# Masked mean of item embeddings projected to item logits plus bias

A Trainium2 kernel in raw Bass, and a series of changes to it. Each change is traced through the code, then its result is given.

The vector engine turns ids into `keys`, takes the eight largest per user each round, and hands their row numbers to `pool`, which gathers `rows` that the vector engine weights by `keep` and adds into `acc`. The 512 users go in two passes of two 128-user tiles; each mean is transposed by PE and split into `user_hi` and `user_lo`. For 5 steps of 5 chunks of 500 columns, `sp` loads `w_raw`, `act` and the vector engine split it into `w_hi` and `w_lo`, and PE sums bias and products in five PSUM banks, each used twice a step. `act` copies each bank into its `out_sb` slot and stores it. Semaphores alone order the engines; `out_copied[b]` starts at 1 and `out_stored[b]` at 16, so the first use of a bank passes its waits.

## The reference

~~~python
import numpy as np
import jax
import jax.numpy as jnp
def _softmax(x, axis=-1):
    return jax.nn.softmax(x, axis=axis)
def _gelu(x):
    return jax.nn.gelu(x, approximate=True)
def _silu(x):
    return jax.nn.silu(x)
def _sigmoid(x):
    return jax.nn.sigmoid(x)
def _layernorm(x, axis=-1, eps=1e-05):
    m = jnp.mean(x, axis=axis, keepdims=True)
    v = jnp.var(x, axis=axis, keepdims=True)
    return (x - m) / jnp.sqrt(v + eps)
def _scatter_add(tgt, idx, src, axis=0):
    return tgt.at[idx].add(src)
def _segment_sum(src, seg, n):
    return jax.ops.segment_sum(src, seg, n)
kernel_name = 'mk_rec_standalone_d1_rec_r8_f2e3e9'
def setup_inputs(seed: int=0):
    np.random.seed(seed)
    _w = jnp.asarray
    def _rec_inputs():
        import jax
        import jax.numpy as jnp
        _rk = jax.random.key(seed)
        r_sequence_ids = jax.random.randint(jax.random.fold_in(_rk, 1), (512, 200), 35, 109962, jnp.int32)
        return r_sequence_ids
    r_sequence_ids = _rec_inputs()
    def _L0_rec_setup():
        import jax, jax.numpy as jnp
        import numpy as np
        N_ITEMS = 12500
        HIDDEN = 512
        BATCH = 64
        SEQ = 200
        key = jax.random.key(seed)
        k1, k2, k3 = jax.random.split(key, 3)
        sequence_ids = jax.random.randint(k1, (BATCH, SEQ), 0, 13750, dtype=jnp.int64 if jax.config.jax_enable_x64 else jnp.int32)
        emb_table = jax.random.normal(k2, (N_ITEMS, HIDDEN), dtype=jnp.float32) * 0.02
        proj_w = jax.random.normal(k3, (HIDDEN, N_ITEMS), dtype=jnp.float32) * 0.02
        proj_b = jnp.zeros((N_ITEMS,), dtype=jnp.float32)
        return {'sequence_ids': sequence_ids, 'emb_table': emb_table, 'proj_w': proj_w, 'proj_b': proj_b}
    _L0_rec_all = _L0_rec_setup()
    _L0_rec_in = {k: v for k, v in _L0_rec_all.items() if k in ('emb_table', 'proj_w', 'proj_b')}
    del _L0_rec_all
    return {'r_sequence_ids': r_sequence_ids, 'L0_rec_emb_table': _L0_rec_in['emb_table'], 'L0_rec_proj_w': _L0_rec_in['proj_w'], 'L0_rec_proj_b': _L0_rec_in['proj_b']}
def reference(r_sequence_ids, L0_rec_emb_table, L0_rec_proj_w, L0_rec_proj_b):
    import jax
    import jax.numpy as jnp
    def _L0_rec_ref(sequence_ids, emb_table, proj_w, proj_b):
        import jax, jax.numpy as jnp
        import numpy as np
        N_ITEMS = 12500
        HIDDEN = 512
        BATCH = 64
        SEQ = 200
        valid = sequence_ids < emb_table.shape[0]
        safe_ids = jnp.where(valid, sequence_ids, 0)
        seq_emb = emb_table[safe_ids]
        seq_emb = seq_emb * valid[..., None].astype(seq_emb.dtype)
        denom = jnp.maximum(valid.sum(axis=1, keepdims=True).astype(seq_emb.dtype), 1.0)
        user_repr = seq_emb.sum(axis=1) / denom
        logits = user_repr @ proj_w + proj_b
        return logits
    y = _L0_rec_ref(r_sequence_ids, L0_rec_emb_table, L0_rec_proj_w, L0_rec_proj_b)
    return y
_drawn_inputs = setup_inputs
def setup_inputs(seed=0):
    import zlib
    import numpy as np
    out = dict(_drawn_inputs(seed))
    spreads = {'L0_rec_proj_b': (0.0, 0.1)}
    factors = {'L0_rec_emb_table': 2.919, 'L0_rec_proj_w': 2.915}
    for name, (base, spread) in spreads.items():
        noise = np.random.default_rng([zlib.crc32(name.encode()), seed]).standard_normal(out[name].shape)
        drawn = base * np.exp(spread * noise) if base else spread * noise
        out[name] = jnp.asarray(drawn.astype(out[name].dtype))
    for name, factor in factors.items():
        out[name] = (out[name] * factor).astype(out[name].dtype)
    return out
~~~

## The kernel

This version passes the check below.

~~~python
from contextlib import ExitStack
import concourse.bass as bass
from concourse import mybir
ALU = mybir.AluOpType
ACT = mybir.ActivationFunctionType
AX = mybir.AxisListType
F32 = mybir.dt.float32
F32R = mybir.dt.float32r
I32 = mybir.dt.int32
U32 = mybir.dt.uint32
P = 128
TILES_PER_PASS = 2
SLOTS = 8
GROUP = 4
RING = 5
LOW = 32
def build_program(nc, ids_dram, table_dram, weight_dram, bias_dram, out_dram):
    users, seq = ids_dram.shape
    items, hidden = table_dram.shape
    tiles = users // P
    passes = tiles // TILES_PER_PASS
    depth = hidden // P
    chunk = items // (RING * RING)
    steps = items // (chunk * RING)
    rows_out = TILES_PER_PASS * P
    assert chunk * RING * steps == items and chunk <= 512 and chunk % 2 == 0 and passes == 2
    with ExitStack() as ctx:
        def sb(name, shape, dt):
            return ctx.enter_context(nc.sbuf_tensor(name, shape, dt))
        def ps(name, shape):
            return ctx.enter_context(nc.psum_tensor(name, shape, F32))
        def sem(name):
            return ctx.enter_context(nc.semaphore(name))
        ids = sb("ids", [P, tiles, seq], I32)
        keys = sb("keys", [P, tiles, seq], F32)
        top = sb("top", [P, passes, TILES_PER_PASS, SLOTS], F32)
        pick = sb("pick", [P, passes, TILES_PER_PASS, SLOTS], I32)
        keep = sb("keep", [P, passes, TILES_PER_PASS, SLOTS], F32)
        first = sb("first", [P, passes, TILES_PER_PASS, SLOTS], F32)
        count = sb("count", [P, tiles], F32)
        denom = sb("denom", [P, tiles], F32)
        share = sb("share", [P, tiles], F32)
        most = sb("most", [1, passes], F32)
        most_up = sb("most_up", [1, passes], I32)
        rounds = sb("rounds", [1, passes], I32)
        valid = ids[:, :, :].bitcast(F32)
        rows = sb("rows", [P, TILES_PER_PASS, SLOTS, hidden], F32)
        acc = sb("acc", [P, TILES_PER_PASS, 2, hidden], F32)
        user_hi = sb("user_hi", [P, passes, TILES_PER_PASS, depth, P], F32R)
        user_lo = sb("user_lo", [P, passes, TILES_PER_PASS, depth, P], F32R)
        w_raw = sb("w_raw", [P, RING, depth, chunk], F32)
        w_hi = sb("w_hi", [P, RING, depth, chunk], F32R)
        w_lo = sb("w_lo", [P, RING, depth, chunk], F32R)
        out_sb = sb("out_sb", [P, RING, chunk], F32)
        bias_parts = sb("bias_parts", [P, steps, chunk], F32R)
        bias_raw = out_sb[:, :, :].rearrange("p a n -> p (a n)").rearrange("p (a n) -> p a n", n=chunk)
        pick_row = sb("pick_row", [P, RING, P], F32R)
        ramp = acc[:, 0, :, :].rearrange("p a n -> p (a n)")[:, 0:RING * P].bitcast(I32)
        pick_low = acc[:, 1, :, :].rearrange("p a n -> p (a n)")[:, 0:RING * P]
        ramp_sq = acc[:, 1, :, :].rearrange("p a n -> p (a n)")[:, RING * P:RING * P + P].bitcast(I32)
        ident = sb("ident", [P, P], F32)
        out_ps = [ps(f"out_ps{b}", [P, chunk]) for b in range(RING)]
        user_ps = [ps(f"user_ps{t}", [P, depth, P]) for t in range(TILES_PER_PASS)]
        count_ps = ps("count_ps", [P, tiles * P])
        ids_landed = sem("ids_landed")
        bias_landed = sem("bias_landed")
        ramps_made = sem("ramps_made")
        keys_made = sem("keys_made")
        counted = sem("counted")
        count_steps = sem("count_steps")
        bias_cleared = sem("bias_cleared")
        pick_row_steps = sem("pick_row_steps")
        ident_made = sem("ident_made")
        bias_rounded = sem("bias_rounded")
        counts_turned = sem("counts_turned")
        rounds_ready = sem("rounds_ready")
        sorted_steps = [sem(f"sorted_steps{p}") for p in range(passes)]
        picks_ready = [[[sem(f"picks_ready{p}_{t}_{g}") for g in range(2)] for t in range(2)] for p in range(passes)]
        row_landed = [[[sem(f"row_landed{p}_{t}_{k}") for k in range(SLOTS)] for t in range(2)] for p in range(passes)]
        groups_started = sem("groups_started")
        rows_added = [sem(f"rows_added{p}") for p in range(passes)]
        mean_steps = [sem(f"mean_steps{p}") for p in range(passes)]
        mean_turned = [[sem(f"mean_turned{p}_{t}") for t in range(2)] for p in range(passes)]
        user_hi_ready = [[sem(f"user_hi_ready{p}_{t}") for t in range(2)] for p in range(passes)]
        user_lo_ready = [[sem(f"user_lo_ready{p}_{t}") for t in range(2)] for p in range(passes)]
        w_landed = [sem(f"w_landed{j}") for j in range(RING)]
        w_hi_ready = [sem(f"w_hi_ready{j}") for j in range(RING)]
        w_lo_ready = [sem(f"w_lo_ready{j}") for j in range(RING)]
        out_summed = [sem(f"out_summed{b}") for b in range(RING)]
        out_copied = [sem(f"out_copied{b}") for b in range(RING)]
        out_stored = [sem(f"out_stored{b}") for b in range(RING)]
        w_view = weight_dram.rearrange("(k p) n -> p k n", p=P)
        bias_view = bias_dram.rearrange("(i j n) -> j i n", j=RING, n=chunk)
        block = ctx.enter_context(nc.Block())
        def place(j, t):
            n = TILES_PER_PASS * j + t
            return n % RING, n // RING
        @block.sync
        def _(sp):
            sp.dma_start(ids[:, :, :], ids_dram.rearrange("(t p) s -> p t s", p=P)).then_inc(ids_landed, 16)
            sp.dma_start(bias_raw[0:RING], bias_view).then_inc(bias_landed, 16)
            sp.dma_start(bias_raw[LOW:LOW + RING], bias_view).then_inc(bias_landed, 16)
            for j in range(RING):
                sp.dma_start(w_raw[:, j], w_view[:, :, j * chunk:(j + 1) * chunk]).then_inc(w_landed[j], 16)
            for p in range(passes):
                with sp.Fori(0 if p else 1, steps) as i:
                    for j in range(RING):
                        sp.wait_ge(w_hi_ready[j], i + p * steps)
                        sp.wait_ge(w_lo_ready[j], i + p * steps)
                        sp.dma_start(w_raw[:, j], w_view[:, :, bass.ds(i * (RING * chunk) + j * chunk, chunk)]
                                     ).then_inc(w_landed[j], 16)
        @block.gpsimd
        def _(pool):
            pool.iota(ramp.rearrange("p (j m) -> p j m", m=P), [[-1, RING], [0, P]], base=0,
                      channel_multiplier=1).then_inc(ramps_made, 1)
            pool.iota(ramp_sq, [[-1, P]], base=0, channel_multiplier=1).then_inc(ramps_made, 1)
            def gather_group(p, r, t, g):
                pool.wait_ge(picks_ready[p][t][g], r + 1)
                pool.sem_inc(groups_started, 1)
                for k in range(g * GROUP, (g + 1) * GROUP):
                    pool.indirect_dma_start(
                        rows[:, t, k, :], None, table_dram,
                        bass.IndirectOffsetOnAxis(pick[:, p, t, k:k + 1].bitcast(U32), 0),
                        bounds_check=items - 1, oob_is_err=False).then_inc(row_landed[p][t][k], 16)
            def gather_round(p, r):
                for g in range(2):
                    for t in range(TILES_PER_PASS):
                        gather_group(p, r, t, g)
            gather_round(0, 0)
            pool.wait_ge(rounds_ready, 1)
            rounds_of = [pool.value_load(rounds[0:1, p:p + 1], min_val=2, max_val=seq // SLOTS)
                         for p in range(passes)]
            with pool.Fori(1, rounds_of[0]) as r:
                gather_round(0, r)
            pool.wait_ge(mean_steps[0], 1)
            gather_round(1, 0)
            with pool.Fori(1, steps) as r:
                gather_round(1, r)
            with pool.If(rounds_of[1] > steps):
                with pool.Fori(steps, rounds_of[1]) as r:
                    gather_round(1, r)
        @block.tensor
        def _(pe):
            pe.wait_ge(counted, 2)
            pe.wait_ge(ident_made, 1)
            for t in range(tiles):
                mm = pe.matmul(count_ps[0:1, t * P:(t + 1) * P], count[:, t:t + 1], ident[:, :],
                               start=True, stop=True)
            mm.then_inc(counts_turned, 1)
            for p in range(passes):
                for t in range(TILES_PER_PASS):
                    pe.wait_ge(mean_steps[p], 4)
                    for k in range(depth):
                        mm = pe.transpose(user_ps[t][:, k, :], acc[:, t, 0, k * P:(k + 1) * P], ident[:, :])
                    mm.then_inc(mean_turned[p][t], 1)
                if p == 0:
                    pe.wait_ge(bias_rounded, 3)
                    pe.wait_ge(pick_row_steps, 2)
                for t in range(TILES_PER_PASS):
                    pe.wait_ge(user_hi_ready[p][t], 1)
                    pe.wait_ge(user_lo_ready[p][t], 1)
                with pe.Fori(0, steps) as i:
                    for j in range(RING):
                        pe.wait_ge(w_hi_ready[j], i + p * steps + 1)
                        pe.wait_ge(w_lo_ready[j], i + p * steps + 1)
                        for t in range(TILES_PER_PASS):
                            b, before = place(j, t)
                            pe.wait_ge(out_copied[b], 2 * i + 2 * p * steps + before + 1)
                            pe.matmul(out_ps[b][:, :], pick_row[:, j, :],
                                      bias_parts[:, :, :].rearrange("p i n -> p (i n)")[:, bass.ds(i * chunk, chunk)],
                                      start=True, stop=False)
                            for k in range(depth):
                                hi, lo = user_hi[:, p, t, k, :], user_lo[:, p, t, k, :]
                                pe.matmul(out_ps[b][:, :], hi, w_hi[:, j, k, :], start=False, stop=False)
                                pe.matmul(out_ps[b][:, :], hi, w_lo[:, j, k, :], start=False, stop=False)
                                mm = pe.matmul(out_ps[b][:, :], lo, w_hi[:, j, k, :],
                                               start=False, stop=(k == depth - 1))
                            mm.then_inc(out_summed[b], 1)
        @block.scalar
        def _(act):
            for b in range(RING):
                act.sem_inc(out_copied[b], 1)
                act.sem_inc(out_stored[b], 16)
            act.wait_ge(bias_cleared, 1)
            act.wait_ge(bias_landed, 32)
            for lo in (0, LOW):
                act.activation(bias_parts[lo:lo + RING], bias_raw[lo:lo + RING], ACT.Copy).then_inc(bias_rounded, 1)
            def take_high(m, j):
                act.wait_ge(w_landed[j], 16 * m + 16)
                if not (isinstance(m, int) and m == 0):
                    b, before = place(j, TILES_PER_PASS - 1)
                    act.wait_ge(out_summed[b], 2 * m - 1 + before)
                act.activation(w_hi[:, j], w_raw[:, j], ACT.Copy).then_inc(w_hi_ready[j], 1)
            def put_out(p, i, j):
                m = i + p * steps
                for t in range(TILES_PER_PASS):
                    b, before = place(j, t)
                    act.wait_ge(out_summed[b], 2 * m + before + 1)
                    act.wait_ge(out_stored[b], 32 * m + 16 * before + 16)
                    act.activation(out_sb[:, b, :], out_ps[b][:, :], ACT.Copy).then_inc(out_copied[b], 1)
                for t in range(TILES_PER_PASS):
                    b, before = place(j, t)
                    act.wait_ge(out_copied[b], 2 * m + before + 2)
                    act.dma_start(out_dram[p * rows_out + t * P:p * rows_out + (t + 1) * P,
                                           bass.ds(i * (RING * chunk) + j * chunk, chunk)],
                                  out_sb[:, b, :]).then_inc(out_stored[b], 16)
            for j in range(RING):
                take_high(0, j)
            act.wait_ge(bias_rounded, 3)
            for p in range(passes):
                for t in range(TILES_PER_PASS):
                    act.wait_ge(mean_turned[p][t], 1)
                    act.activation(user_hi[:, p, t], user_ps[t][:, :, :], ACT.Copy).then_inc(user_hi_ready[p][t], 1)
                with act.Fori(0, steps - 1) as i:
                    for j in range(RING):
                        take_high(i + p * steps + 1, j)
                        put_out(p, i, j)
                for j in range(RING):
                    if p < passes - 1:
                        take_high((p + 1) * steps, j)
                    put_out(p, steps - 1, j)
            for b in range(RING):
                act.wait_ge(out_stored[b], 32 * passes * steps + 16)
        @block.vector
        def _(dve):
            taken = [[0], [0]]
            def step(p, ins):
                taken[p][0] += 1
                ins.then_inc(sorted_steps[p], 1)
            def settled(p, base=0):
                dve.wait_ge(sorted_steps[p], base + taken[p][0])
            def refill(p, t, g, base=0, source=None):
                s = slice(g * GROUP, (g + 1) * GROUP)
                tile = keys[:, p * TILES_PER_PASS + t, :]
                dve.tensor_scalar(pick[:, p, t, s], top[:, p, t, s] if source is None else source, -1.0, float(items),
                                  ALU.mult, ALU.add).then_inc(picks_ready[p][t][g], 1)
                if g == 1:
                    step(p, dve.match_replace(tile, top[:, p, t, :], tile, 0.0))
                if g == 1 and source is None:
                    settled(p, base)
                    step(p, dve.tensor_scalar(keep[:, p, t, s], pick[:, p, t, s], float(items), None, ALU.is_lt))
                else:
                    step(p, dve.tensor_scalar(keep[:, p, t, s], top[:, p, t, s], 0.0, None, ALU.is_gt))
                if g == 1 and source is not None:
                    settled(p, base)
                if g == 1:
                    step(p, dve.max(top[:, p, t, :], tile))
            ROUND_STEPS = 8
            def first_picks(p):
                for t in range(TILES_PER_PASS):
                    step(p, dve.max(top[:, p, t, :], keys[:, p * TILES_PER_PASS + t, :]))
                for t in range(TILES_PER_PASS):
                    settled(p)
                    step(p, dve.tensor_scalar(first[:, p, t, :], top[:, p, t, :], 1.0, None, ALU.max))
                    settled(p)
                    for g in range(2):
                        refill(p, t, g, source=first[:, p, t, g * GROUP:(g + 1) * GROUP])
            def add_group(p, r, t, g):
                added = 2 * SLOTS * r + g * TILES_PER_PASS * GROUP + t * GROUP
                settled(p, r * ROUND_STEPS)
                for k in range(g * GROUP, (g + 1) * GROUP):
                    row, weight, total = rows[:, t, k, :], keep[:, p, t, k:k + 1], acc[:, t, k % 2, :]
                    dve.wait_ge(row_landed[p][t][k], 16 * r + 16)
                    if isinstance(r, int) and r == 0 and k < 2:
                        dve.tensor_scalar(total, row, weight, None, ALU.mult).then_inc(rows_added[p], 1)
                    else:
                        dve.wait_ge(rows_added[p], added - 1)
                        dve.scalar_tensor_tensor(out=total, in0=row, scalar=weight, in1=total,
                                                 op0=ALU.mult, op1=ALU.add).then_inc(rows_added[p], 1)
                    added = added + 1
                dve.wait_ge(rows_added[p], added)
                refill(p, t, g, r * ROUND_STEPS)
            def add_round(p, r):
                for g in range(2):
                    for t in range(TILES_PER_PASS):
                        add_group(p, r, t, g)
            def loop_round(p, r):
                at = taken[p][0]
                add_round(p, r)
                taken[p][0] = at
            def take_low(m, j):
                dve.wait_ge(w_hi_ready[j], m + 1)
                dve.tensor_tensor(w_lo[:, j], w_raw[:, j], w_hi[:, j].bitcast(F32), ALU.subtract
                                  ).then_inc(w_lo_ready[j], 1)
            def mean_of(p):
                for t in range(TILES_PER_PASS):
                    dve.tensor_tensor(acc[:, t, 0, :], acc[:, t, 0, :], acc[:, t, 1, :], ALU.add
                                      ).then_inc(mean_steps[p], 1)
                for t in range(TILES_PER_PASS):
                    dve.wait_ge(mean_steps[p], t + 1)
                    dve.tensor_scalar(acc[:, t, 0, :], acc[:, t, 0, :],
                                      share[:, p * TILES_PER_PASS + t:p * TILES_PER_PASS + t + 1], None, ALU.mult
                                      ).then_inc(mean_steps[p], 1)
                for t in range(TILES_PER_PASS):
                    dve.wait_ge(user_hi_ready[p][t], 1)
                    dve.tensor_tensor(user_lo[:, p, t], user_ps[t][:, :, :], user_hi[:, p, t].bitcast(F32), ALU.subtract
                                      ).then_inc(user_lo_ready[p][t], 1)
            dve.wait_ge(ids_landed, 16)
            dve.tensor_scalar(keys[:, :, :], ids[:, :, :], -1.0, float(items), ALU.mult, ALU.add).then_inc(keys_made, 1)
            dve.wait_ge(keys_made, 1)
            dve.tensor_scalar(valid, keys[:, :, :], 0.0, None, ALU.is_gt).then_inc(counted, 1)
            first_picks(0)
            dve.wait_ge(counted, 1)
            dve.tensor_reduce(count[:, :], valid, AX.X, ALU.add).then_inc(counted, 1)
            dve.wait_ge(ramps_made, 2)
            dve.tensor_scalar(ident[:, :], ramp_sq, 0.0, None, ALU.is_equal).then_inc(ident_made, 1)
            first_picks(1)
            dve.tensor_scalar(denom[:, :], count[:, :], 1.0, None, ALU.max).then_inc(count_steps, 1)
            dve.wait_ge(count_steps, 1)
            dve.reciprocal(share[:, :], denom[:, :]).then_inc(count_steps, 1)
            dve.wait_ge(counts_turned, 1)
            dve.tensor_reduce(most[:, :], count_ps[0:1, :].rearrange("o (p u) -> o p u", p=passes), AX.X, ALU.max
                              ).then_inc(count_steps, 1)
            dve.wait_ge(count_steps, 3)
            for p, least in enumerate((2, steps)):
                dve.tensor_scalar(most_up[:, p:p + 1], most[:, p:p + 1], float(least * SLOTS), float(SLOTS - 1),
                                  ALU.max, ALU.add).then_inc(count_steps, 1)
            dve.wait_ge(count_steps, 5)
            dve.tensor_scalar(rounds[:, :], most_up[:, :], SLOTS.bit_length() - 1, None, ALU.logical_shift_right
                              ).then_inc(rounds_ready, 1)
            dve.memset(bias_parts[:, :, :].bitcast(F32), 0.0).then_inc(bias_cleared, 1)
            dve.tensor_scalar(pick_low, ramp, float(LOW), None, ALU.is_equal).then_inc(pick_row_steps, 1)
            dve.wait_ge(pick_row_steps, 1)
            dve.scalar_tensor_tensor(out=pick_row[:, :, :].rearrange("p j m -> p (j m)"), in0=ramp, scalar=0.0,
                                     in1=pick_low, op0=ALU.is_equal, op1=ALU.add).then_inc(pick_row_steps, 1)
            dve.wait_ge(pick_row_steps, 2)
            add_round(0, 0)
            dve.wait_ge(bias_rounded, 2)
            low = slice(LOW, LOW + RING)
            dve.tensor_tensor(bias_parts[low], bias_raw[low], bias_parts[low].bitcast(F32), ALU.subtract
                              ).then_inc(bias_rounded, 1)
            for j in range(2):
                take_low(0, j)
            dve.wait_ge(rounds_ready, 1)
            rounds_of = [dve.value_load(rounds[0:1, p:p + 1], min_val=2, max_val=seq // SLOTS)
                         for p in range(passes)]
            taken[0][0] -= ROUND_STEPS
            with dve.Fori(1, rounds_of[0]) as r:
                loop_round(0, r)
            mean_of(0)
            for j in range(2, RING):
                take_low(0, j)
            def step_of_pass(p, i, last=False):
                at = taken[1][0]
                for j in range(RING):
                    if not last:
                        take_low(i + p * steps + 1, j)
                    if p == 0 and j > 0:
                        add_group(1, i, (j - 1) % 2, (j - 1) // 2)
                taken[1][0] = at
            dve.wait_ge(mean_turned[0][1], 1)
            for j in range(RING):
                take_low(1, j)
                if j > 0:
                    add_group(1, 0, (j - 1) % 2, (j - 1) // 2)
            taken[1][0] -= ROUND_STEPS
            with dve.Fori(1, steps) as i:
                step_of_pass(0, i)
            with dve.If(rounds_of[1] > steps):
                with dve.Fori(steps, rounds_of[1]) as r:
                    loop_round(1, r)
            mean_of(1)
            with dve.Fori(0, steps - 1) as i:
                step_of_pass(1, i)
def kernel(r_sequence_ids, L0_rec_emb_table, L0_rec_proj_w, L0_rec_proj_b):
    import numpy as np
    import concourse.bacc as bacc
    from concourse.bass_utils import run_bass_kernel_spmd
    given = {"ids": r_sequence_ids, "table": L0_rec_emb_table, "weight": L0_rec_proj_w, "bias": L0_rec_proj_b}
    arrays = {f"{name}_dram": np.ascontiguousarray(a) for name, a in given.items()}
    nc = bacc.Bacc("TRN2", target_bir_lowering=False, num_devices=1)
    args = [nc.dram_tensor(name, a.shape, mybir.dt.from_np(a.dtype), kind="ExternalInput").ap()
            for name, a in arrays.items()]
    shape = (arrays["ids_dram"].shape[0], arrays["weight_dram"].shape[1])
    out = nc.dram_tensor("logits_dram", shape, F32, kind="ExternalOutput").ap()
    build_program(nc, *args, out)
    result = run_bass_kernel_spmd(nc, [arrays], core_ids=[0])
    return result.results[0]["logits_dram"]
~~~

## The check

Each version is built for the chip and then run in the instruction-level simulator with its race detector on. The run must end, and the outputs must be finite and agree with the reference within bounds. A version can fail by a data race (a PSUM bank conflict among them), a semaphore race, a deadlock, NaN or inf, wrong values, a read of memory that it has not written, or a refusal by the build. The simulator fills memory that was never written with NaN and refuses most reads of bytes that still belong to an earlier tile.

## Change 1, to the kernel above

~~~diff
--- before.py
+++ after.py
@@ -132,7 +132,7 @@
                          for p in range(passes)]
             with pool.Fori(1, rounds_of[0]) as r:
                 gather_round(0, r)
-            pool.wait_ge(mean_steps[0], 1)
+            pool.wait_ge(rows_added[0], rounds_of[0] * (2 * SLOTS))
             gather_round(1, 0)
             with pool.Fori(1, steps) as r:
                 gather_round(1, r)
~~~

This change makes `pool` wait for `rows_added[0]` to reach sixteen per round, instead of for `mean_steps[0]`, before it gathers for the second pass. Two things are to be checked: whether `rounds_of[0] * (2 * SLOTS)` equals the increments the first pass gives `rows_added[0]`, and whether that count implies every first-pass read of `rows` has finished before `gather_round(1, 0)` overwrites it.

The first pass enters `add_group` from `add_round(0, 0)` and from `dve.Fori(1, rounds_of[0])`, which makes `rounds_of[0]` rounds. One `add_round` visits 2 groups on 2 tiles, and each visit issues 4 instructions carrying `.then_inc(rows_added[p], 1)`. That is 16 per round, the value of `2 * SLOTS`. Pool and the vector engine load the same `rounds[0:1, p:p + 1]`, so the target is reached, and only by the last increment.

Each of those instructions is the `tensor_scalar` or `scalar_tensor_tensor` that takes `rows[:, t, k, :]` as input, and its increment fires on completion. The full count means that every first-pass read of `rows` is over. It covers the first-pass gathers too, since each read follows a wait on `row_landed[p][t][k]` for `16 * r + 16`. The second pass's indices are guarded by `picks_ready[1][t][g]`, which `gather_group` waits for. `mean_of(0)`, which can now overlap the new gathers, works on `acc`, `share` and the user tiles, not on `rows`.

Verdict: it passes the check.

Result: the version passed the check.

## Change 2, to the kernel above

~~~diff
--- before.py
+++ after.py
@@ -100,10 +100,8 @@
             sp.dma_start(ids[:, :, :], ids_dram.rearrange("(t p) s -> p t s", p=P)).then_inc(ids_landed, 16)
             sp.dma_start(bias_raw[0:RING], bias_view).then_inc(bias_landed, 16)
             sp.dma_start(bias_raw[LOW:LOW + RING], bias_view).then_inc(bias_landed, 16)
-            for j in range(RING):
-                sp.dma_start(w_raw[:, j], w_view[:, :, j * chunk:(j + 1) * chunk]).then_inc(w_landed[j], 16)
             for p in range(passes):
-                with sp.Fori(0 if p else 1, steps) as i:
+                with sp.Fori(0, steps) as i:
                     for j in range(RING):
                         sp.wait_ge(w_hi_ready[j], i + p * steps)
                         sp.wait_ge(w_lo_ready[j], i + p * steps)
~~~

This change removes the separate first loads of `w_raw` and starts the first pass's `sp` loop at zero, so the loop issues them. Two things are to be checked: whether the waits on `w_hi_ready[j]` and `w_lo_ready[j]` let the first iteration through with no prior increment, and whether `w_landed[j]` still counts one load per step in the order `take_high` expects.

In the first iteration `i` and `p` are 0, so `sp.wait_ge(w_hi_ready[j], i + p * steps)` and the matching wait on `w_lo_ready[j]` ask for 0, which needs no increment. The five loads go out into slots that hold nothing yet. From `i` = 1 the two waits ask for one `take_high` and one `take_low` per earlier load, so both readers of `w_raw[:, j]` are done before it is overwritten.

The column start `i * (RING * chunk) + j * chunk` is `j * 500` at `i` = 0, the slice of the removed lines. Each slot then receives loads `m` = `i + p * steps` = 0 to 9 in that order, 16 per load, and `take_high(m, j)` waits for `16 * m + 16`, which is load `m` complete. A later load cannot fill that count early: load `m` is issued only once `w_hi_ready[j]` is `m`, and that increment follows a wait on `w_landed[j]` for `16 * m`. One load per slot is in flight.

Verdict: it passes the check.

Result: the version passed the check.

## Change 3, on top of change 2

~~~diff
--- before.py
+++ after.py
@@ -163,7 +163,7 @@
                         pe.wait_ge(w_lo_ready[j], i + p * steps + 1)
                         for t in range(TILES_PER_PASS):
                             b, before = place(j, t)
-                            pe.wait_ge(out_copied[b], 2 * i + 2 * p * steps + before + 1)
+                            pe.wait_ge(out_copied[b], 2 * i + 2 * p * steps + before)
                             pe.matmul(out_ps[b][:, :], pick_row[:, j, :],
                                       bias_parts[:, :, :].rearrange("p i n -> p (i n)")[:, bass.ds(i * chunk, chunk)],
                                       start=True, stop=False)
@@ -194,7 +194,7 @@
                 for t in range(TILES_PER_PASS):
                     b, before = place(j, t)
                     act.wait_ge(out_summed[b], 2 * m + before + 1)
-                    act.wait_ge(out_stored[b], 32 * m + 16 * before + 16)
+                    act.wait_ge(out_stored[b], 32 * m + 16 * before)
                     act.activation(out_sb[:, b, :], out_ps[b][:, :], ACT.Copy).then_inc(out_copied[b], 1)
                 for t in range(TILES_PER_PASS):
                     b, before = place(j, t)
~~~

This change lowers the tensor engine's wait on `out_copied[b]` by one and the wait on `out_stored[b]` before the copy into `out_sb` by 16, keeping the starting increments. Two things are to be checked: whether the previous copy out of `out_ps[b]` has finished before the `start=True` matmul overwrites it, and whether the previous store from `out_sb[:, b, :]` has landed before that slot is rewritten.

Bank 0 serves `n` = 0 (`j` = 0, `t` = 0) and `n` = 5 (`j` = 2, `t` = 1). `act.sem_inc(out_copied[b], 1)` puts `out_copied[0]` at 1 before any copy, and the copy of `n` = 0 lifts it to 2. In the first step PE now waits for 0 at `n` = 0 and for 1 at `n` = 5, so the second wait is met without that copy. PE's other waits at `j` = 2 ask `out_copied[4]` for 0, and `w_hi_ready[2]` and `w_lo_ready[2]` for 1, which `take_high(0, 2)` and `take_low(0, 2)` give independently of it. The `start=True` matmul can write `out_ps[0]` while `act` reads it. The Trainium skill, "PSUM — Partial Sum Buffer", states that the hardware does not arbitrate such a pair and that the read mostly gets wrong data.

The `out_stored[b]` wait is a second fault: the starting 16 meets the 16 asked at `n` = 5, so `out_sb[:, 0, :]` can be rewritten under its first store. That copy needs `out_summed[0]` at 2, given by these same matmuls, so the bank conflict is met first.

Verdict: it fails with a data race.

Result: the version failed with a data race.

~~~text
PsumBankConflict: PSUM bank conflict (core 0): PE WRITE(out_ps0) and the earlier Activation READ(out_ps0) both use PSUM bank 0, partitions 0-31, and nothing orders them: the earlier instruction is Activation instruction #11 and engine PE is only synchronized with Activation instructions through #9. Two engines may not access one 2048-byte PSUM bank within the same 32-partition quadrant at the same time, reads included and whether or not their bytes overlap (here partitions 0-127 on Activation and 0-127 on PE): the bank is one single-ported RAM per partition and the hardware does not arbitrate. On trn2 the NEFF runs to completion and NRT reports TRAINIUM_NC_ERROR_TYPE_PSUM_COLLISION (NRT_EXEC_COMPLETED_WITH_ERR, code 1004), a colliding read can return corrupted data and a colliding Activation or DVE write is mostly dropped; measured for every pairing of a PE write, an Activation read or write and a DVE read or write in one block, clean across quadrants and across banks. Order the two with a semaphore wait, or put them on different banks. (neuron-cc's scheduler fences such pairs, in a pass concourse does not run; Tile serializes the accesses to each PSUM bank.)
[cut]
~~~

## Change 4, to the kernel above

~~~diff
--- before.py
+++ after.py
@@ -282,7 +282,8 @@
                 dve.wait_ge(w_hi_ready[j], m + 1)
                 dve.tensor_tensor(w_lo[:, j], w_raw[:, j], w_hi[:, j].bitcast(F32), ALU.subtract
                                   ).then_inc(w_lo_ready[j], 1)
-            def mean_of(p):
+            def mean_of(p, total_rows):
+                dve.wait_ge(rows_added[p], total_rows)
                 for t in range(TILES_PER_PASS):
                     dve.tensor_tensor(acc[:, t, 0, :], acc[:, t, 0, :], acc[:, t, 1, :], ALU.add
                                       ).then_inc(mean_steps[p], 1)
@@ -298,8 +299,8 @@
             dve.wait_ge(ids_landed, 16)
             dve.tensor_scalar(keys[:, :, :], ids[:, :, :], -1.0, float(items), ALU.mult, ALU.add).then_inc(keys_made, 1)
             dve.wait_ge(keys_made, 1)
+            first_picks(0)
             dve.tensor_scalar(valid, keys[:, :, :], 0.0, None, ALU.is_gt).then_inc(counted, 1)
-            first_picks(0)
             dve.wait_ge(counted, 1)
             dve.tensor_reduce(count[:, :], valid, AX.X, ALU.add).then_inc(counted, 1)
             dve.wait_ge(ramps_made, 2)
@@ -337,7 +338,7 @@
             taken[0][0] -= ROUND_STEPS
             with dve.Fori(1, rounds_of[0]) as r:
                 loop_round(0, r)
-            mean_of(0)
+            mean_of(0, rounds_of[0] * (2 * SLOTS))
             for j in range(2, RING):
                 take_low(0, j)
             def step_of_pass(p, i, last=False):
@@ -359,7 +360,7 @@
             with dve.If(rounds_of[1] > steps):
                 with dve.Fori(steps, rounds_of[1]) as r:
                     loop_round(1, r)
-            mean_of(1)
+            mean_of(1, rounds_of[1] * (2 * SLOTS))
             with dve.Fori(0, steps - 1) as i:
                 step_of_pass(1, i)
 def kernel(r_sequence_ids, L0_rec_emb_table, L0_rec_proj_w, L0_rec_proj_b):
~~~

This change moves `first_picks(0)` ahead of the instruction that computes `valid` from `keys`, and makes `mean_of` wait for a total on `rows_added[p]`. Two things are to be checked: whether `keys` still holds every user's original values when `valid` is computed from it, and whether `rounds_of[p] * (2 * SLOTS)` equals the increments `rows_added[p]` receives in each pass.

`first_picks(0)` calls `refill` with `g` = 1 for each tile, and that branch runs `dve.match_replace(tile, top[:, p, t, :], tile, 0.0)` on `tile = keys[:, p * TILES_PER_PASS + t, :]`. It zeroes the eight largest keys of every user in tiles 0 and 1, users 0 to 255. `settled(p, base)` waits for that write, and only afterwards does `dve.tensor_scalar` set `valid` by `ALU.is_gt` against 0.0, so those eight score 0.

A user with 20 valid ids gets `count` 12. The eight picks taken before the zeroing are still gathered and added under `keep`, so even with all 20 rows summed, `share` is 1/12 where 1/20 is due. `most` is lowered too, which can cut `rounds_of[0]` and lose rows. Tiles 2 and 3 are untouched, as `first_picks(1)` still follows.

On `rows_added[p]`, each round gives 2 × 2 × 4 = 16 increments, and loops and target use the same `rounds_of[p]`, so the wait is met. The run ends with first-pass means scaled wrongly.

Verdict: it gives wrong values.

Result: the version gave wrong values.

~~~text
output 0 (512, 12500): relative error 8.479e-02 (under 2e-2 is asked for); farthest at (95, 4518): 0.37970656156539917 for 0.12520059943199158
~~~

## Change 5, to the kernel above

~~~diff
--- before.py
+++ after.py
@@ -200,7 +200,7 @@
                     act.activation(out_sb[:, b, :], out_ps[b][:, :], ACT.Copy).then_inc(out_copied[b], 1)
                 for t in range(TILES_PER_PASS):
                     b, before = place(j, t)
-                    act.wait_ge(out_copied[b], 2 * m + before + 2)
+                    act.wait_ge(out_copied[b], 2 * m + before + 1)
                     act.dma_start(out_dram[p * rows_out + t * P:p * rows_out + (t + 1) * P,
                                            bass.ds(i * (RING * chunk) + j * chunk, chunk)],
                                   out_sb[:, b, :]).then_inc(out_stored[b], 16)
@@ -220,7 +220,7 @@
                         take_high((p + 1) * steps, j)
                     put_out(p, steps - 1, j)
             for b in range(RING):
-                act.wait_ge(out_stored[b], 32 * passes * steps + 16)
+                act.wait_ge(out_stored[b], 32 * passes * steps)
         @block.vector
         def _(dve):
             taken = [[0], [0]]
~~~

This change lowers by one the wait on `out_copied[b]` before each output store and by 16 the closing wait on `out_stored[b]`, keeping the starting increments of both. Two things are to be checked: whether the copy into `out_sb[:, b, :]` has completed before the `dma_start` that reads it, and whether the closing wait covers the last store from each slot.

`act.sem_inc(out_copied[b], 1)` puts `out_copied[0]` at 1 before any output exists. In `put_out(0, 0, 0)` slot 0 has `m` = 0 and `before` = 0, so the wait ahead of its store is now for 1, while the copy into `out_sb[:, 0, :]` would lift the count to 2. The waits of the `t` = 1 copy in between count PE's sums and slot 1's stores. Copy and `dma_start` share the `act` stream, but the Trainium skill, "PSUM — Partial Sum Buffer", states that the sequencer waits for earlier instructions to be dispatched, not to complete. So the copy is dispatched, the wait passes on the starting increment, and the DMA can read slot 0 while the copy is still writing it.

The closing wait is a second fault. A slot makes 20 stores of 16 on top of the starting 16, 336 in all, and 320 is reached with the last store still outstanding. That line comes after every store, so the unordered read at the first store is met first.

Verdict: it fails with a data race.

Result: the version failed with a data race.

~~~text
RaceCondition: Single-core race (core 0)
READ(out_sb) without proper synchronization with prior op WRITE(out_sb) which is Activation instruction #11, but this READ is only synchronized with Activation instructions through #9. The current op is SDMA packets on HWDGE queue of Activation (qActDynamicHW) engines 0,1,2,3,4,5,6,7,8,9,10,11,12,13,14,15 (#0 on engine 0).
Prior Instruction I-919 : ACT Activation wait:S[out_stored0]>=R[Activation_tmp_916] out=[dt.float32@out_sb_set:[[2500, 128], [1, 500]]] in=[dt.float32@out_ps0_set:[[500, 128], [1, 500]], 0, 1, 0] func=ActivationFunctionType.Copy  update:S[out_copied0]++1
[cut]
~~~

## Change 6, to the kernel above

~~~diff
--- before.py
+++ after.py
@@ -196,11 +196,11 @@
                 for t in range(TILES_PER_PASS):
                     b, before = place(j, t)
                     act.wait_ge(out_summed[b], 2 * m + before + 1)
-                    act.wait_ge(out_stored[b], 32 * m + 16 * before + 16)
+                    act.wait_ge(out_stored[b], 32 * m + 16 * before)
                     act.activation(out_sb[:, b, :], out_ps[b][:, :], ACT.Copy).then_inc(out_copied[b], 1)
                 for t in range(TILES_PER_PASS):
                     b, before = place(j, t)
-                    act.wait_ge(out_copied[b], 2 * m + before + 2)
+                    act.wait_ge(out_copied[b], 2 * m + before + 1)
                     act.dma_start(out_dram[p * rows_out + t * P:p * rows_out + (t + 1) * P,
                                            bass.ds(i * (RING * chunk) + j * chunk, chunk)],
                                   out_sb[:, b, :]).then_inc(out_stored[b], 16)
~~~

This change lowers two waits in `put_out`, the one on `out_stored[b]` by 16 and the one on `out_copied[b]` by one, keeping the starting increments of both. Two things are to be checked: whether the slot's previous store has landed before the copy rewrites `out_sb[:, b, :]`, and whether that copy has completed before the `dma_start` that reads the slot.

Slot 0 serves `n` = 0 (`j` = 0, `t` = 0) and `n` = 5 (`j` = 2, `t` = 1), and `out_stored[0]` starts at 16. In the first step the copy of `n` = 0 waits for 0 and has no earlier store to respect. The copy of `n` = 5 waits for 16, which the starting increment meets, while the landed store of `n` = 0 would show 32. That copy can rewrite the slot under a store, which is one fault, first reached at `j` = 2.

The store of `n` = 0 comes earlier, at `j` = 0. `out_copied[0]` starts at 1, the copy of `n` = 0 lifts it to 2, and the wait before the `dma_start` now asks for `2 * 0 + 0 + 1` = 1. It passes without the copy. Standing behind the copy on the `act` stream does not make the DMA wait for its completion, and the `t` = 1 copy's waits concern bank 1. The first store can therefore read `out_sb[:, 0, :]` while it is being written, before any slot is reused.

Verdict: it fails with a data race.

Result: the version failed with a data race.

~~~text
RaceCondition: Single-core race (core 0)
READ(out_sb) without proper synchronization with prior op WRITE(out_sb) which is Activation instruction #11, but this READ is only synchronized with Activation instructions through #9. The current op is SDMA packets on HWDGE queue of Activation (qActDynamicHW) engines 0,1,2,3,4,5,6,7,8,9,10,11,12,13,14,15 (#0 on engine 0).
Prior Instruction I-917 : ACT Activation wait:S[out_stored0]>=R[Activation_tmp_914] out=[dt.float32@out_sb_set:[[2500, 128], [1, 500]]] in=[dt.float32@out_ps0_set:[[500, 128], [1, 500]], 0, 1, 0] func=ActivationFunctionType.Copy  update:S[out_copied0]++1
[cut]
~~~

## Change 7, to the kernel above

~~~diff
--- before.py
+++ after.py
@@ -282,7 +282,8 @@
                 dve.wait_ge(w_hi_ready[j], m + 1)
                 dve.tensor_tensor(w_lo[:, j], w_raw[:, j], w_hi[:, j].bitcast(F32), ALU.subtract
                                   ).then_inc(w_lo_ready[j], 1)
-            def mean_of(p):
+            def mean_of(p, total_rows):
+                dve.wait_ge(rows_added[p], total_rows)
                 for t in range(TILES_PER_PASS):
                     dve.tensor_tensor(acc[:, t, 0, :], acc[:, t, 0, :], acc[:, t, 1, :], ALU.add
                                       ).then_inc(mean_steps[p], 1)
@@ -337,7 +338,7 @@
             taken[0][0] -= ROUND_STEPS
             with dve.Fori(1, rounds_of[0]) as r:
                 loop_round(0, r)
-            mean_of(0)
+            mean_of(0, rounds_of[0] * (2 * SLOTS))
             for j in range(2, RING):
                 take_low(0, j)
             def step_of_pass(p, i, last=False):
@@ -359,7 +360,7 @@
             with dve.If(rounds_of[1] > steps):
                 with dve.Fori(steps, rounds_of[1]) as r:
                     loop_round(1, r)
-            mean_of(1)
+            mean_of(1, rounds_of[1] * (2 * SLOTS))
             with dve.Fori(0, steps - 1) as i:
                 step_of_pass(1, i)
 def kernel(r_sequence_ids, L0_rec_emb_table, L0_rec_proj_w, L0_rec_proj_b):
~~~

This change gives `mean_of` a `total_rows` argument and makes it wait for `rows_added[p]` to reach that value before it adds the halves of `acc`. Two things are to be checked: whether `rounds_of[1] * (2 * SLOTS)` equals the second pass's increments whether or not the `dve.If` body runs, and whether `rounds_of[0] * (2 * SLOTS)` equals those of round zero plus the first-pass loop.

`add_group` gives 4 increments. After `take_low(1, j)`, the calls for `j` = 1 to 4 cover both tiles and both groups of round 0: 16. `dve.Fori(1, steps)` repeats those four calls for rounds 1 to 4, reaching 80. `rounds_of[1]` is `most` raised to at least `steps * SLOTS` = 40, plus 7, shifted right by 3, so it is 5 or more. At 5 the `dve.If` body is skipped and the target is 5 × 16 = 80. Above 5, `dve.Fori(steps, rounds_of[1])` adds 16 for each further round, giving 16 × `rounds_of[1]`.

In the first pass `add_round(0, 0)` gives 16 and `dve.Fori(1, rounds_of[0])` gives 16 for each of `rounds_of[0]` - 1 rounds, with `rounds_of[0]` at least 2. The sum is `rounds_of[0] * (2 * SLOTS)`. The last group of round `r` ends with `added` at `16 * r + 16` and `dve.wait_ge(rows_added[p], added)`, so the count already stands at the target when `mean_of` begins, and its wait passes.

Verdict: it passes the check.

Result: the version passed the check.

## Change 8, to the kernel above

~~~diff
--- before.py
+++ after.py
@@ -196,7 +196,7 @@
                 for t in range(TILES_PER_PASS):
                     b, before = place(j, t)
                     act.wait_ge(out_summed[b], 2 * m + before + 1)
-                    act.wait_ge(out_stored[b], 32 * m + 16 * before + 16)
+                    act.wait_ge(out_stored[b], 32 * m + 16 * before)
                     act.activation(out_sb[:, b, :], out_ps[b][:, :], ACT.Copy).then_inc(out_copied[b], 1)
                 for t in range(TILES_PER_PASS):
                     b, before = place(j, t)
~~~

This change lowers by 16 the wait on `out_stored[b]` that precedes the copy into `out_sb` in `put_out`, keeping the starting increment of 16. Two things are to be checked: whether the previous store from `out_sb[:, b, :]` has fully landed before the copy rewrites that slot, and whether the remaining waits on `act` order those two accesses when `before` is 0 and when it is 1.

`act.sem_inc(out_stored[b], 16)` means that a slot with `2 * m + before` earlier stores, all landed, shows `32 * m + 16 * before + 16`. The wait now asks for one store less. Slot 0 serves `n` = 0 and `n` = 5 (`j` = 2, `t` = 1). In the first step the store of `n` = 0 takes the count from 16 to 32, but the copy of `n` = 5 asks for 16, which was there before that store was issued. The Trainium skill, "DMA: Bandwidth & Descriptors", states that only a DMA's full increment shows its data landed.

The copy's other wait, `out_summed[0]` for 2, shows PE's sums; PE itself waited on `out_copied[0]` for 2, the earlier copy. The wait ahead of the `dma_start` orders copy before store, not store before next copy. With `before` = 1 the slot is thus rewritten while its store may still be reading. With `before` = 0 the gap is the same from `m` = 1, 32 × `m` against 32 × `m` + 16. The `n` = 5 copy meets it first.

Verdict: it fails with a data race.

Result: the version failed with a data race.

~~~text
RaceCondition: Single-core race (core 0)
WRITE(out_sb) without proper synchronization with prior op READ(out_sb) that updates out_stored0 to 32, but this WRITE only waited on out_stored0 >= 0. The prior op is SDMA packets on HWDGE queue of Activation (qActDynamicHW) engines 0,1,2,3,4,5,6,7,8,9,10,11,12,13,14,15 (#0 on engine 0).
Prior Instruction I-928 : ACT DMACopy out=[dt.float32@logits_dram_set:R[Activation_tmp_926][[12500, 128], [1, 500]], R64[Activation_bcreg1_lo:Activation_bcreg1_hi]] in=[dt.float32@out_sb_set:[[2500, 128], [1, 500]], R64[Activation_bcreg1_lo:Activation_bcreg1_hi]] queue=qActDynamicHW mode=Copy oob_is_err=True cce_op=AluOpType.bypass single_packet=False ant_dge_precooked=True  update:S[out_stored0]+=16
[cut]
~~~
